# Cross-attention followed by six layers of windowed self-attention and gated feed-forward

A Trainium2 kernel in raw Bass, and a series of changes to it. Each change is traced through the code, then its result is given.

A prologue computes cross-attention for four batches, adds it to the rows of x1 and normalises them into xT. The main part then cuts 24 groups (6 layers of 4 batches) into 192 units, each one token tile of 128 rows and one half of the 16 heads. Every engine runs the same loop of slots, and each stage of a unit is issued a fixed number of slots after the unit's first stage, so several units are in flight. Matmul results pass through the QK banks, SC_BANK and three RING banks taken in turns; ring_made and ring_read count the fills and evictions of each ring bank. The sync engine copies value rows from vs into vw by DMA under two vw_dma semaphores, one for each parity of the unit, and all order between engines comes from explicit semaphore waits.

## The inputs

The reference program's inputs, by name, type and shape:

~~~text
x: float32 [4, 512, 128]
ctx_1024: float32 [4, 77, 128]
g_xattn: float32 [1]
g_ffn: float32 [1]
L0_xattn_Wq: float32 [128, 128]
L0_xattn_bq: float32 [128]
L0_xattn_Wk: float32 [128, 128]
L0_xattn_bk: float32 [128]
L0_xattn_Wv: float32 [128, 128]
L0_xattn_bv: float32 [128]
L0_xattn_Wo: float32 [128, 128]
L0_xattn_bo: float32 [128]
L0_ffn_Wqkv: float32 [6, 128, 3072]
L0_ffn_q_scale: float32 [6, 64]
L0_ffn_k_scale: float32 [6, 64]
L0_ffn_Wo: float32 [6, 1024, 128]
L0_ffn_ln_g: float32 [6, 128]
L0_ffn_ln_b: float32 [6, 128]
L0_ffn_W1: float32 [6, 128, 682]
L0_ffn_b1: float32 [6, 682]
L0_ffn_W2: float32 [6, 341, 128]
L0_ffn_b2: float32 [6, 128]
~~~

## The kernel

This version passes the check below. Parts that the changes do not touch are left out, as marked.

~~~python
from contextlib import ExitStack
import numpy as np
import concourse.bass as bass
from concourse import mybir
F32 = mybir.dt.float32
BF16 = mybir.dt.bfloat16
ALU = mybir.AluOpType
ACT = mybir.ActivationFunctionType
AX = mybir.AxisListType
P = 128
B, N, C = 4, 512, 128
CTX = 77
DEPTH, HEADS, DH, WIN = 6, 16, 64, 32
INNER = HEADS * DH
DFF = 341
TPG = N // P
GROUPS = DEPTH * B
HALVES = 2
UPG = TPG * HALVES
UNITS = GROUPS * UPG
HU = HEADS // HALVES
HP = HU // 2
UW = HU * DH
NW = P // WIN
BLK = [(0, 128), (128, 128), (256, DFF - 256)]
KO = INNER // P
LN_EPS = 1e-5
NORM_MIN = 1e-12
LN_SHIFT = 2.0 ** 16
SLOTS = UNITS + 22
RINGS = 3
HALF = N // 2
VS = 6
def constants():
    f = np.float32
    half = np.arange(0, DH, 2, dtype=f)
    inv_freq = (f(1.0) / f(10000.0) ** (half / f(DH))).astype(f)
    t = np.arange(N, dtype=f)
    freqs = t[:, None] * inv_freq[None, :]
    base = (half + f(0.4 * DH)) / f(1.4 * DH)
    power = (t - f(N // 2)) / f(WIN // 2)
    scale = base[None, :] ** power[:, None]
    inv = f(1.0) / scale
    cos, sin = np.cos(freqs), np.sin(freqs)
    both = lambda a, b: np.concatenate([a, b], 1)
    qk_scale = f(8.0)
    tables = np.concatenate([
        both(cos * scale, cos * scale) * qk_scale, both(-sin * scale, sin * scale) * qk_scale,
        both(cos * inv, cos * inv), both(-sin * inv, sin * inv)], 1).astype(f)
    rope = tables.reshape(TPG, P, 4 * DH).transpose(1, 0, 2)
    ident = np.eye(P, dtype=f)
    i = np.arange(P)[:, None] % WIN
    j = np.arange(2 * WIN)[None, :]
    seen = (j >= i) & (j <= i + WIN)
    first = seen & ((np.arange(P)[:, None] >= WIN) | (j >= WIN))
    mask = np.where(np.stack([first, seen], 1), f(0.0), f(-3.0e38)).astype(f)
    return np.ascontiguousarray(rope), ident, np.ascontiguousarray(mask)
def build(nc, x_in, ctx_in, g_xattn, g_ffn, Wq, bq, Wk, bk, Wv, bv, Wo_x, bo, Wqkv, q_scale, k_scale,
          Wo, ln_g, ln_b, W1, b1, W2, b2, rope_in, mats_in, mask_in, out):
    ctx = ExitStack()
    with ctx:
        def sb(name, shape, dt=F32):
            return ctx.enter_context(nc.sbuf_tensor(name, shape, dt))
        def sem(name):
            return ctx.enter_context(nc.semaphore(name))
        QK = [ctx.enter_context(nc.psum_tensor(f"qk_bank{i}", [P, 2 * UW], F32)) for i in range(2)]
        SC_BANK = ctx.enter_context(nc.psum_tensor("sc_bank", [P, UW], F32))
        RING = [ctx.enter_context(nc.psum_tensor(f"ring_bank{i}", [P, UW], F32)) for i in range(RINGS)]
# ... lines 69 to 84 left out
        dT = sb("dT", [P, N])
        dsq = sb("dsq", [P, N])
        xnT = sb("xnT", [P, N])
        uT = sb("uT", [P, len(BLK), N])
        rstd = sb("rstd", [P, N])
        minus_half = sb("minus_half", [P, TPG])
        sq = sb("sq", [P, 2 * UW])
        qkn = sb("qkn", [P, 2, 2 * UW])
        turned = sb("turned", [P, 2, 4, UW])
        ss = sb("ss", [P, 2 * HU])
        ssm = sb("ssm", [P, 2, 2 * HU])
        lnn = sb("lnn", [P, 2, 2 * HU])
        seed = sb("seed", [P, 2, 2 * HU])
        step = sb("step", [P, 2 * HU])
        rn = sb("rn", [P, 2, 2 * HU])
        shift_back = sb("shift_back", [P, 1])
        norm_min = sb("norm_min", [P, 2 * HU])
        qT = sb("qT", [P, 2, HP, P])
        kB = sb("kB", [P, HALVES * HP, 2, WIN + N])
        vs = sb("vs", [P, VS, 2, HP, DH])
        vw = sb("vw", [P, 2, NW, 2, HP * DH])
        pr = sb("pr", [P, 2, UW])
        pT = sb("pT", [P, 2, HP, P])
        o = sb("o", [P, 2, UW])
        oT = sb("oT", [P, KO, N])
        mx = sb("mx", [P, 2, HU])
# ... lines 111 to 113 left out
        def take(start, groups, width):
            return free[:, start:start + groups * width].rearrange("p (a c) -> p a c", c=width)
# ... lines 116 to 192 left out
        b_rstd = sem("b_rstd")
        b_x = sem("b_x")
        b_xT = sem("b_xT")
        xT_ready = sem("xT_ready")
        ring_made = [sem(f"ring_made{i}") for i in range(RINGS)]
        ring_read = [sem(f"ring_read{i}") for i in range(RINGS)]
        qk_mm = sem("qk_mm")
        sq_done = sem("sq_done")
        ss_done = sem("ss_done")
        ssm_done = sem("ssm_done")
        ln_done = sem("ln_done")
        seed_done = sem("seed_done")
        newton_done = sem("newton_done")
        rn_done = sem("rn_done")
        qn_done = sem("qn_done")
        kn_done = sem("kn_done")
        q_turned = sem("q_turned")
        k_turned = sem("k_turned")
        q_summed = sem("q_summed")
        k_summed = sem("k_summed")
        sc_open = sem("sc_open")
# ... lines 214 to 227 left out
        past = lambda count: max(count, 0)
        def heads(ap, d=DH):
            return ap.rearrange("p (h d) -> p h d", d=d)
        def spread(ap, n):
            return ap.unsqueeze(2).to_broadcast([P, ap.shape[1], n])
        def place(u):
            g, s = u // UPG, u % UPG
            return g, g // B, g % B, s // HALVES, s % HALVES
        def vw_count(u):
            return 16 * sum(2 * NW + (2 if v % UPG >= HALVES else 0) for v in range(u % 2, u + 1, 2))
        turns = {}
        def made(name, i):
            turn = turns[name, i]
            return ring_made[turn % RINGS], turn // RINGS + 1
        def evicted(name, i):
            turn = turns[name, i]
            return ring_read[turn % RINGS], turn // RINGS + 1
        block = ctx.enter_context(nc.Block())
        @block.tensor
        def _(pe):
            pe.wait_ge(mats_dma, 16 * 2)
            pe.wait_ge(wx_dma, 16 * 5)
            for i in range(4):
                mm = pe.transpose(ps[6][:, i * C:(i + 1) * C], wx_in[:, i, :], ident[:, :])
            mm.then_inc(wxT_mm, 1)
            for b in range(B):
                mm = pe.transpose(ps[7][:, b * CTX:(b + 1) * CTX], ctx_sb[:, b, :], ident[0:CTX, 0:CTX])
            mm.then_inc(ctxT_mm, 1)
            pe.wait_ge(wxT_ev, 1)
            for b in range(B):
# ... lines 258 to 261 left out
                if b == 0:
                    pe.wait_ge(ctxT_ev, 1)
                    pe.matmul(ps[7][:, 0:B * CTX], wxT[:, 1, :], ctxT[:, :, :].rearrange("p b s -> p (b s)"),
                              start=True, stop=True).then_inc(kx_mm, 1)
            pe.wait_ge(kx_ev, 1)
            for b in range(B):
                pe.wait_ge(a_xnTev, b + 1)
                pe.matmul(second_bank[b][:, :], wxT[:, 0, :], xnT_x[b], start=True, stop=True).then_inc(a_q, 1)
            for b in range(B):
                pe.wait_ge(a_qev, b + 1)
                for t in range(TPG):
                    mm = pe.matmul(first_bank[b][:, t * P:t * P + CTX], q_x[b][:, t * P:(t + 1) * P], kxT[:, b, :],
                                   start=True, stop=True)
                mm.then_inc(a_sc, 1)
            for b in range(B):
                mm = pe.matmul(ps[7][0:CTX, b * C:(b + 1) * C], ctxT[:, b, :], wxT[:, 2, :], start=True, stop=True)
            mm.then_inc(vx_mm, 1)
            for b in range(B):
                pe.wait_ge(a_pn, b + 1)
                if b == B - 1:
                    pe.wait_ge(vx_ev, 1)
                for t in range(TPG):
                    mm = pe.transpose(second_bank[b][0:CTX, t * P:(t + 1) * P], pr_x[b][:, t, :], ident[:, :])
                mm.then_inc(a_pT, 1)
            for b in range(B):
                pe.wait_ge(a_pTev, b + 1)
                for t in range(TPG):
# ... lines 289 to 298 left out
                for t in range(TPG):
                    mm = pe.matmul(first_bank[b][:, t * P:(t + 1) * P], rT_x[b][:, t * P:(t + 1) * P], wxT[:, 3, :],
                                   start=True, stop=True)
                mm.then_inc(a_y, 1)
            for b in range(B):
                pe.wait_ge(b_x, 4 * b + 4)
                for t in range(TPG):
                    mm = pe.transpose(second_bank[b][:, t * P:(t + 1) * P], x_nat[b][:, t, :], ident[:, :])
                mm.then_inc(b_xT, 1)
            pe.wait_ge(cst_ready, 3)
            pe.matmul(SC_BANK[:, :], mean_w[:, :], rT_x[1], start=True, stop=True).then_inc(sc_open, 1)
            def turn(name, i):
                turns[name, i] = len(turns)
                return turns[name, i]
            def queries_keys(u):
                if not 0 <= u < UNITS:
                    return
                g, layer, b, t, half = place(u)
                if u % UPG == 0 and layer == 0:
                    pe.wait_ge(xT_ready, 2 * (b + 1))
                if u == 1:
                    pe.wait_ge(xT_ready, 4)
                if u % UPG == 0 and layer > 0:
                    pe.wait_ge(*evicted("down", g - B))
                if u % (UPG * B) == 0:
                    pe.wait_ge(w_dma, 16 * 2 * (1 + B * layer))
                pe.wait_ge(qn_done, past(u - 1))
                tok = xT[:, b, t * P:(t + 1) * P]
                for i in range(2):
                    cut = i * INNER + half * UW
                    mm = pe.matmul(QK[u % 2][:, i * UW:(i + 1) * UW], tok, wqkv[:, layer % 2, cut:cut + UW],
                                   start=True, stop=True)
                mm.then_inc(qk_mm, 1)
            def values(u):
                if not 0 <= u < UNITS:
                    return
                g, layer, b, t, half = place(u)
                i = turn("v", u)
                if u == 0:
                    pe.wait_ge(xT_ready, 2 * B)
                cut = 2 * INNER + half * UW
                pe.wait_ge(ring_read[i % RINGS], i // RINGS)
                pe.matmul(RING[i % RINGS][:, :], xT[:, b, t * P:(t + 1) * P], wqkv[:, layer % 2, cut:cut + UW],
                          start=True, stop=True).then_inc(ring_made[i % RINGS], 1)
            def transpose_q(u):
                if not 0 <= u < UNITS:
# ... lines 345 to 362 left out
            def scores(u):
                if not 0 <= u < UNITS:
                    return
                g, layer, b, t, half = place(u)
                pe.wait_ge(mask_done, u + 1)
                pe.wait_ge(*evicted("q", u))
                for k in range(HP):
                    for w in range(NW):
                        c0 = P * t + WIN * w
                        mm = pe.matmul(heads(SC_BANK[WIN * w:WIN * (w + 1), k * P:(k + 1) * P]),
                                       qT[:, u % 2, k, WIN * w:WIN * (w + 1)],
                                       kB[:, HP * half + k, :, c0:c0 + 2 * WIN], start=False, stop=True,
                                       tile_position=(0, WIN * w), skip_group_check=True)
                mm.then_inc(score_mm, 1)
            def transpose_p(u):
                if not 0 <= u < UNITS:
                    return
                i = turn("p", u)
                pe.wait_ge(ring_read[i % RINGS], i // RINGS)
                pe.wait_ge(exp_done, u + 1)
                for k in range(HP):
                    mm = pe.transpose(RING[i % RINGS][:, k * P:(k + 1) * P], pr[:, u % 2, k * P:(k + 1) * P], ident[:, :])
                mm.then_inc(ring_made[i % RINGS], 1)
            def attend(u):
                if not 0 <= u < UNITS:
                    return
                i = turn("pv", u)
                pe.wait_ge(vw_dma[u % 2], vw_count(u))
                pe.wait_ge(ring_read[i % RINGS], i // RINGS)
                pe.wait_ge(*evicted("p", u))
                for k in range(HP):
                    for w in range(NW):
                        mm = pe.matmul(heads(RING[i % RINGS][WIN * w:WIN * (w + 1), k * P:(k + 1) * P]),
                                       pT[:, u % 2, k, WIN * w:WIN * (w + 1)],
                                       vw[:, u % 2, w, :, k * DH:(k + 1) * DH], start=True, stop=True,
                                       tile_position=(0, WIN * w))
                mm.then_inc(ring_made[i % RINGS], 1)
            def transpose_o(u):
                if not 0 <= u < UNITS:
                    return
                i = turn("o", u)
                pe.wait_ge(ring_read[i % RINGS], i // RINGS)
                pe.wait_ge(*evicted("pv", u))
                for k in range(HP):
                    mm = pe.transpose(RING[i % RINGS][:, k * P:(k + 1) * P], o[:, u % 2, k * P:(k + 1) * P], ident[:, :])
                mm.then_inc(ring_made[i % RINGS], 1)
# ... lines 409 to 434 left out
            def mean(g):
                if not 0 <= g < GROUPS:
                    return
                i = turn("mean", g)
                pe.wait_ge(ring_read[i % RINGS], i // RINGS)
                pe.wait_ge(*evicted("y1", g))
                pe.matmul(RING[i % RINGS][:, :], mean_w[:, :], xT[:, g % B, 0:N],
                          start=True, stop=True).then_inc(ring_made[i % RINGS], 1)
            def variance(g):
# ... lines 444 to 448 left out
                pe.matmul(RING[i % RINGS][:, :], mean_w[:, :], dsq[:, :],
                          start=True, stop=True).then_inc(ring_made[i % RINGS], 1)
            def up(name, j, g, k):
                if not 0 <= g < GROUPS:
# ... lines 453 to 456 left out
                pe.matmul(RING[i % RINGS][:, :], w1[:, DFF * j + k * P:DFF * j + (k + 1) * P], xnT[:, :],
                          start=True, stop=True).then_inc(ring_made[i % RINGS], 1)
            def down(g):
                if not 0 <= g < GROUPS:
# ... lines 461 to 472 left out
                i = turn("out", g)
                pe.wait_ge(ring_read[i % RINGS], i // RINGS)
                pe.wait_ge(*evicted("down", g))
                for t in range(TPG):
                    mm = pe.transpose(RING[i % RINGS][:, t * P:(t + 1) * P], xnT[:, t * P:(t + 1) * P], ident[:, :])
                mm.then_inc(ring_made[i % RINGS], 1)
            for n in range(SLOTS):
                g, s = n // UPG, n % UPG
                queries_keys(n)
                attend(n - 5)
                values(n)
                transpose_o(n - 6)
                scores(n - 3)
                transpose_p(n - 4)
                if s == 0:
                    mean(g - 2)
                if s == 2:
                    fold_bias(g - 2)
                if s == 3:
                    up("gate", 1, g - 2, 0)
                    up("gate", 1, g - 2, 2)
                transpose_k(n - 2)
# ... lines 495 to 513 left out
        def _(act):
            act.wait_ge(wxT_mm, 1)
            act.activation(wxT[:, :, :].rearrange("p a c -> p (a c)"), ps[6][:, :], ACT.Copy).then_inc(wxT_ev, 1)
            act.wait_ge(ctxT_mm, 1)
            act.activation(ctxT[:, :, :].rearrange("p b s -> p (b s)"), ps[7][:, 0:B * CTX], ACT.Copy).then_inc(ctxT_ev, 1)
            act.wait_ge(cst_ready, 3)
            act.wait_ge(mats_dma, 16 * 2)
            for b in range(B):
                act.wait_ge(a_xnT, b + 1)
                act.activation(xnT_x[b], first_bank[b][:, :], ACT.Copy).then_inc(a_xnTev, 1)
                if b == 0:
                    act.wait_ge(small_dma, 16 * 6)
                    act.wait_ge(kx_mm, 1)
                    act.activation(kxT[:, :, :].rearrange("p b s -> p (b s)"), ps[7][:, 0:B * CTX], ACT.Identity,
                                   bias=bcol[:, 1:2]).then_inc(kx_ev, 1)
                    act.activation(tg[:, :], gcol[:, :], ACT.Tanh).then_inc(tanh_ready, 1)
            for b in range(B):
                act.wait_ge(a_q, b + 1)
                act.activation(q_x[b], second_bank[b][:, :], ACT.Identity, bias=bcol[:, 0:1]).then_inc(a_qev, 1)
            for b in range(B):
                act.wait_ge(a_sub, b + 1)
                act.activation(pr_x[b], pr_x[b], ACT.Exp, scale=float(C) ** -0.5).then_inc(a_exp, 1)
            for b in range(B):
                act.wait_ge(a_pT, b + 1)
                act.activation(pT_x[b][0:CTX, :], second_bank[b][0:CTX, :], ACT.Copy).then_inc(a_pTev, 1)
            for b in range(B):
                act.wait_ge(a_rT, b + 1)
                act.activation(rT_x[b], second_bank[b][:, :], ACT.Copy).then_inc(a_rTev, 1)
            for b in range(B):
                act.wait_ge(b_xT, b + 1)
                act.activation(xT[0:64, b, 0:N], second_bank[b][0:64, :], ACT.Copy).then_inc(xT_ready, 1)
                act.activation(xT[64:C, b, 1:N + 1], second_bank[b][64:C, :], ACT.Copy).then_inc(xT_ready, 1)
            act.preload_act_table_set("natural_log_exp_and_others")
            act.wait_ge(zero_ready, 2)
            def squares(u):
                if not 0 <= u < UNITS:
                    return
                act.wait_ge(ss_done, u)
                act.wait_ge(qk_mm, u + 1)
                act.activation(sq[:, :], QK[u % 2][:, :], ACT.Square).then_inc(sq_done, 1)
            def copy_v(u):
                if not 0 <= u < UNITS:
                    return
                i = turns["v", u]
                if u >= VS - 2:
                    act.wait_ge(vw_dma[u % 2], vw_count(u - VS + 2))
                act.wait_ge(ring_made[i % RINGS], i // RINGS + 1)
                act.activation(vs[:, u % VS], RING[i % RINGS][:, :].rearrange("p (k h d) -> p h k d", h=2, d=DH),
                               ACT.Copy).then_inc(ring_read[i % RINGS], 1)
            def norm_seed(u):
                if not 0 <= u < UNITS:
                    return
                act.wait_ge(ssm_done, u + 1)
                act.activation(lnn[:, u % 2, :], ssm[:, u % 2, :], ACT.Ln, scale=LN_SHIFT).then_inc(ln_done, 1)
                act.wait_ge(ln_done, u + 1)
                act.activation(seed[:, u % 2, :], lnn[:, u % 2, :], ACT.Exp, bias=shift_back[:, 0:1],
                               scale=-0.5).then_inc(seed_done, 1)
            def copy_qT(u):
                if not 0 <= u < UNITS:
                    return
                i = turns["q", u]
                act.wait_ge(score_mm, past(u - 1))
                act.wait_ge(ring_made[i % RINGS], i // RINGS + 1)
                act.activation(flat(qT[:, u % 2]), RING[i % RINGS][:, :], ACT.Copy).then_inc(ring_read[i % RINGS], 1)
            def copy_kB(u):
                if not 0 <= u < UNITS:
                    return
                g, layer, b, t, half = place(u)
                i = turns["k", u]
                act.wait_ge(ring_made[i % RINGS], i // RINGS + 1)
                for h in range(2):
                    ev = act.activation(kB[64 * h:64 * h + 64, HP * half:HP * half + HP, h, WIN + P * t:WIN + P * t + P],
                                        RING[i % RINGS][64 * h:64 * h + 64, :].rearrange("p (k q) -> p k q", q=P), ACT.Copy)
                ev.then_inc(ring_read[i % RINGS], 1)
            def fill_mask(u):
# ... lines 589 to 593 left out
                act.activation(heads(SC_BANK[:, :]), mask_f[:, min(u % UPG // HALVES, 1), :].unsqueeze(1).to_broadcast(
                    [P, HU, 2 * WIN]), ACT.Copy).then_inc(mask_done, 1)
            def exponentials(u):
                if not 0 <= u < UNITS:
                    return
                act.wait_ge(sub_done, u + 1)
                act.activation(pr[:, u % 2, :], pr[:, u % 2, :], ACT.Exp).then_inc(exp_done, 1)
            def copy_pT(u):
                if not 0 <= u < UNITS:
                    return
                i = turns["p", u]
                if u >= 2:
                    act.wait_ge(*made("pv", u - 2))
                act.wait_ge(ring_made[i % RINGS], i // RINGS + 1)
                act.activation(flat(pT[:, u % 2]), RING[i % RINGS][:, :], ACT.Copy).then_inc(ring_read[i % RINGS], 1)
# ... lines 609 to 619 left out
            def square_d(g):
                if not 0 <= g < GROUPS:
                    return
                act.wait_ge(*evicted("mean", g))
                act.activation(dsq[:, :], dT[:, :], ACT.Square).then_inc(dsq_done, 1)
            def rstd_seed(g):
                if not 0 <= g < GROUPS:
                    return
                act.wait_ge(*evicted("var", g))
                act.activation(rstd[:, :], dsq[:, :], ACT.Ln).then_inc(f_ln, 1)
                act.wait_ge(f_ln, g + 1)
                act.activation(rstd[:, :], rstd[:, :], ACT.Exp, scale=-0.5).then_inc(f_seeded, 1)
                act.wait_ge(f_seeded, g + 1)
                act.activation(xnT[:, :], rstd[:, :], ACT.Square, scale=0.5 ** 0.5).then_inc(f_half, 1)
            def gelu_table(g):
                if 0 <= g < GROUPS:
                    act.preload_act_table(ACT.Gelu)
# ... lines 637 to 639 left out
            def gelu(g, k):
                if not 0 <= g < GROUPS:
                    return
                i, m = turns[f"gate{k}", g], BLK[k][1]
                act.wait_ge(*evicted("fold", g - g % B))
                act.wait_ge(ring_made[i % RINGS], i // RINGS + 1)
                act.activation(uT[0:m, k, :], RING[i % RINGS][0:m, :], ACT.Gelu,
                               bias=b1f[0:m, g // B % 2, 3 + k:4 + k]).then_inc(ring_read[i % RINGS], 1)
            for n in range(SLOTS):
                g, s = n // UPG, n % UPG
                copy_qT(n - 3)
                norm_seed(n - 1)
                if s == 1:
                    square_d(g - 2)
                if s == 3:
                    gelu_table(g - 2)
                copy_v(n)
                copy_oT(n - 6)
                squares(n)
                copy_pT(n - 4)
                if s == 3:
                    gelu(g - 2, 0)
                    gelu(g - 2, 2)
                copy_kB(n - 2)
                if s == 2:
                    rstd_seed(g - 2)
                if s == 3:
                    gelu(g - 2, 1)
                fill_mask(n - 2)
                if s == 3:
                    exp_table(g - 2)
                exponentials(n - 3)
        @block.vector
        def _(dve):
            dve.memset(minus_half[:, :], -0.5).then_inc(cst_ready, 1)
            dve.memset(shift_back[:, :], 0.5 * float(np.log(LN_SHIFT))).then_inc(cst_ready, 1)
            dve.memset(norm_min[:, :], NORM_MIN ** 2)
            dve.memset(mean_w[:, :], 1.0 / C).then_inc(cst_ready, 1)
            dve.memset(xT[64:C, :, 0:1], 0.0)
            dve.memset(kB[:, 0:2, :, :], 0.0).then_inc(zero_ready, 1)
            def statistics(b, src, stat):
                for t in range(TPG):
                    dve.bn_stats(stats_x[b][:, t, :], src(b, t)).then_inc(stat, 1)
                dve.wait_ge(stat, 2 * TPG * b + TPG)
                for t in range(TPG):
                    dve.bn_aggr(mv_x[b][:, t, :], stats_x[b][:, t, :]).then_inc(stat, 1)
            def normalise(b, src, dst, stat, rst, done):
                dve.wait_ge(rst, 2 * b + 2)
                dve.wait_ge(stat, 2 * TPG * b + 2 * TPG)
                for t in range(TPG):
                    dve.tensor_scalar(dst[b][:, t, :], src(b, t), mv_x[b][:, t, 0:1], rstd_x[b][:, t:t + 1],
                                      ALU.subtract, ALU.mult).then_inc(done, 1)
            row = lambda b, t: x1[:, TPG * b + t, :]
            for b in range(B + 1):
# ... lines 694 to 698 left out
            dve.wait_ge(small_dma, 16 * 6)
            dve.wait_ge(tanh_ready, 1)
            dve.tensor_scalar(bo_t, bias_x[:, 1, :], tg[:, 0:1], None, ALU.mult).then_inc(bo_ready, 1)
            for b in range(B):
                dve.wait_ge(a_sc, b + 1)
                sc = heads(first_bank[b][:, :], P)[:, :, 0:CTX]
                dve.tensor_reduce(mx_x[b], sc, AX.X, ALU.max).then_inc(a_mx, 1)
                dve.wait_ge(a_mx, b + 1)
                dve.tensor_tensor(pr_x[b], sc, spread(mx_x[b], CTX), ALU.subtract).then_inc(a_sub, 1)
            dve.wait_ge(vx_mm, 1)
            dve.tensor_tensor(vx[:, :, :], heads(ps[7][0:CTX, :], C),
                              bias_x[0:CTX, 0, :].unsqueeze(1).to_broadcast([CTX, B, C]), ALU.add).then_inc(vx_ev, 1)
            for b in range(B):
                dve.wait_ge(a_exp, b + 1)
                dve.tensor_reduce(rs_x[b], pr_x[b], AX.X, ALU.add).then_inc(a_sum, 1)
                dve.wait_ge(a_sum, b + 1)
                dve.reciprocal(rr_x[b], rs_x[b]).then_inc(a_rec, 1)
                dve.wait_ge(a_rec, b + 1)
                dve.tensor_tensor(pr_x[b], pr_x[b], spread(rr_x[b], CTX), ALU.mult).then_inc(a_pn, 1)
            for b in range(B):
                dve.wait_ge(a_att, b + 1)
                dve.wait_ge(a_xn, 4 * b + 4)
                dve.tensor_tensor(res_x[b], heads(first_bank[b][:, :], P), xn_x[b], ALU.add).then_inc(a_res, 1)
            for b in range(B + 1):
                if b < B:
                    rows = x1[:, TPG * b:TPG * (b + 1), :]
                    dve.wait_ge(a_y, b + 1)
                    dve.wait_ge(bo_added, b + 1)
                    dve.scalar_tensor_tensor(out=rows, in0=heads(first_bank[b][:, :], P), scalar=tg[:, 0:1],
                                             in1=rows, op0=ALU.mult, op1=ALU.add).then_inc(a_x1, 1)
                    dve.wait_ge(a_x1, b + 1)
                    statistics(b, row, b_stat)
                if b > 0:
                    normalise(b - 1, row, x_nat, b_stat, b_rstd, b_x)
            def sum_squares(u):
                if not 0 <= u < UNITS:
                    return
                dve.wait_ge(sq_done, u + 1)
                dve.tensor_reduce(ss[:, :], heads(sq[:, :]), AX.X, ALU.add).then_inc(ss_done, 1)
            def clamp_squares(u):
                if not 0 <= u < UNITS:
                    return
                dve.wait_ge(ss_done, u + 1)
                dve.tensor_tensor(ssm[:, u % 2, :], ss[:, :], norm_min[:, :], ALU.max).then_inc(ssm_done, 1)
            def newton(u):
                if not 0 <= u < UNITS:
                    return
                sd, r = seed[:, u % 2, :], rn[:, u % 2, :]
                dve.wait_ge(seed_done, u + 1)
                dve.scalar_tensor_tensor(out=step[:, :], in0=sd, scalar=-0.5, in1=sd,
                                         op0=ALU.mult, op1=ALU.mult).then_inc(newton_done, 1)
                dve.wait_ge(newton_done, 2 * u + 1)
                dve.tensor_tensor(step[:, :], step[:, :], ssm[:, u % 2, :], ALU.mult).then_inc(newton_done, 1)
                dve.wait_ge(newton_done, 2 * u + 2)
                dve.scalar_tensor_tensor(out=r, in0=step[:, :], scalar=1.5, in1=sd,
                                         op0=ALU.add, op1=ALU.mult).then_inc(rn_done, 1)
            def scale_k(u):
                if not 0 <= u < UNITS:
                    return
                dve.wait_ge(k_turned, past(2 * (u - 1)))
                dve.wait_ge(rn_done, u + 1)
                dve.tensor_tensor(heads(qkn[:, u % 2, UW:]), heads(QK[u % 2][:, UW:]), spread(rn[:, u % 2, HU:], DH),
                                  ALU.mult).then_inc(kn_done, 1)
            def scale_q(u):
                if not 0 <= u < UNITS:
                    return
                dve.wait_ge(q_turned, past(2 * (u - 1)))
                dve.wait_ge(rn_done, u + 1)
                dve.tensor_tensor(heads(qkn[:, u % 2, 0:UW]), heads(QK[u % 2][:, 0:UW]), spread(rn[:, u % 2, 0:HU], DH),
                                  ALU.mult).then_inc(qn_done, 1)
            def maxima(u):
                if not 0 <= u < UNITS:
                    return
                dve.wait_ge(score_mm, u + 1)
                dve.tensor_reduce(mx[:, u % 2, :], heads(SC_BANK[:, :]), AX.X, ALU.max).then_inc(max_done, 1)
            def less_maxima(u):
                if not 0 <= u < UNITS:
                    return
                if u >= 2:
                    dve.wait_ge(*evicted("p", u - 2))
                dve.wait_ge(max_done, u + 1)
                dve.tensor_tensor(heads(pr[:, u % 2, :]), heads(SC_BANK[:, :]), spread(mx[:, u % 2, :], DH),
                                  ALU.subtract).then_inc(sub_done, 1)
            def sum_p(u):
                if not 0 <= u < UNITS:
                    return
                dve.wait_ge(exp_done, u + 1)
                dve.tensor_reduce(rs[:, u % 2, :], heads(pr[:, u % 2, :]), AX.X, ALU.add).then_inc(sum_done, 1)
            def invert_sum(u):
                if not 0 <= u < UNITS:
                    return
                if u >= 2:
                    dve.wait_ge(*evicted("pv", u - 2))
                dve.wait_ge(sum_done, u + 1)
                dve.reciprocal(rr[:, u % 2, :], rs[:, u % 2, :]).then_inc(rec_done, 1)
            def scale_o(u):
                if not 0 <= u < UNITS:
                    return
                if u >= 2:
                    dve.wait_ge(*evicted("o", u - 2))
                i = turns["pv", u]
                dve.wait_ge(rec_done, u + 1)
                dve.wait_ge(ring_made[i % RINGS], i // RINGS + 1)
                dve.tensor_tensor(heads(o[:, u % 2, :]), heads(RING[i % RINGS][:, :]), spread(rr[:, u % 2, :], DH),
                                  ALU.mult).then_inc(ring_read[i % RINGS], 1)
            def add_attention(g, h):
                if not 0 <= g < GROUPS:
                    return
                i = turns[f"y{h}", g]
                low, high = xT[0:64, g % B, HALF * h:HALF * (h + 1)], xT[64:C, g % B, HALF * h + 1:HALF * (h + 1) + 1]
                dve.wait_ge(ring_made[i % RINGS], i // RINGS + 1)
                dve.tensor_tensor(low, low, RING[i % RINGS][0:64, 0:HALF], ALU.add)
                dve.tensor_tensor(high, high, RING[i % RINGS][64:C, 0:HALF], ALU.add).then_inc(ring_read[i % RINGS], 1)
# ... lines 812 to 818 left out
            def centre(g):
                if not 0 <= g < GROUPS:
                    return
                i = turns["mean", g]
                dve.wait_ge(ring_made[i % RINGS], i // RINGS + 1)
                dve.tensor_tensor(dT[:, :], RING[i % RINGS][:, :], xT[:, g % B, 0:N],
                                  ALU.subtract).then_inc(ring_read[i % RINGS], 1)
            def add_eps(g):
                if not 0 <= g < GROUPS:
                    return
                i = turns["var", g]
                dve.wait_ge(ring_made[i % RINGS], i // RINGS + 1)
                dve.tensor_scalar(dsq[:, :], RING[i % RINGS][:, :], LN_EPS, None,
                                  ALU.add).then_inc(ring_read[i % RINGS], 1)
            def rstd_newton(g):
                if not 0 <= g < GROUPS:
                    return
                dve.wait_ge(f_half, g + 1)
                dve.tensor_tensor(dsq[:, :], dsq[:, :], xnT[:, :], ALU.mult).then_inc(f_newton, 1)
                dve.wait_ge(f_newton, g + 1)
                dve.scalar_tensor_tensor(out=rstd[:, :], in0=dsq[:, :], scalar=1.5, in1=rstd[:, :],
                                         op0=ALU.subtract, op1=ALU.mult).then_inc(rstd_done, 1)
            def layer_norm(g):
                if not 0 <= g < GROUPS:
                    return
                dve.wait_ge(rstd_done, g + 1)
                dve.scalar_tensor_tensor(out=xnT[:, :], in0=dT[:, :], scalar=cols[:, g // B, 0:1], in1=rstd[:, :],
                                         op0=ALU.mult, op1=ALU.mult).then_inc(xn_done, 1)
            def gated(g, k):
                if not 0 <= g < GROUPS:
                    return
                i, m = turns[f"a{k}", g], BLK[k][1]
                dve.wait_ge(*evicted(f"gate{k}", g))
                dve.wait_ge(ring_made[i % RINGS], i // RINGS + 1)
                dve.scalar_tensor_tensor(out=uT[0:m, k, :], in0=RING[i % RINGS][0:m, :],
                                         scalar=b1f[0:m, g // B % 2, k:k + 1], in1=uT[0:m, k, :],
                                         op0=ALU.add, op1=ALU.mult).then_inc(ring_read[i % RINGS], 1)
            def add_ffn(g):
                if not 0 <= g < GROUPS:
# ... lines 858 to 864 left out
                dve.scalar_tensor_tensor(out=to[1], in0=RING[i % RINGS][64:C, :], scalar=cols[64:C, layer, 8:9], in1=high,
                                         op0=ALU.add, op1=ALU.add).then_inc(ring_read[i % RINGS], 1)
            def finish(g):
                if not GROUPS - B <= g < GROUPS:
                    return
                i, b = turns["out", g], g % B
                rows = x1[:, TPG * b:TPG * (b + 1), :].rearrange("p t c -> p (t c)")
                dve.wait_ge(ring_made[i % RINGS], i // RINGS + 1)
                dve.scalar_tensor_tensor(out=rows, in0=RING[i % RINGS][:, :], scalar=tg[:, 1:2], in1=rows,
                                         op0=ALU.mult, op1=ALU.add).then_inc(ring_read[i % RINGS], 1)
            for n in range(SLOTS):
                g, s = n // UPG, n % UPG
                sum_p(n - 5)
                newton(n - 2)
                scale_k(n - 2)
                scale_q(n - 2)
                maxima(n - 4)
                invert_sum(n - 5)
                less_maxima(n - 4)
                if s == 1:
                    centre(g - 2)
                if s == 2:
                    add_eps(g - 2)
                if s == 3:
                    add_bias(g - 2)
                if s == 5:
                    gated(g - 2, 2)
                if s == 6:
                    gated(g - 2, 1)
                sum_squares(n - 1)
                if s == 0:
                    add_ffn(g - 3)
                clamp_squares(n - 1)
                if s == 3:
                    add_attention(g - 1, 0)
                    rstd_newton(g - 2)
                if s == 7:
                    add_attention(g - 1, 1)
                if s == 4:
                    gated(g - 2, 0)
                scale_o(n - 5)
                if s == 3:
                    layer_norm(g - 2)
                if s == 1:
                    finish(g - 3)
        @block.gpsimd
        def _(pool):
            pool.memset(cols[:, :, :], 0.0).then_inc(cols_zero, 1)
            pool.memset(w1[:, 2 * DFF:], 0.0).then_inc(w1_pad, 1)
            pool.memset(kB[:, 2:, :, :], 0.0).then_inc(zero_ready, 1)
            pool.wait_ge(cst_ready, 1)
            def inverse_roots(stat, rst):
                for b in range(B):
                    pool.wait_ge(stat, 2 * TPG * b + 2 * TPG)
                    pool.tensor_scalar(vare_x[b], mv_x[b][:, :, 1], LN_EPS, None, ALU.add).then_inc(rst, 1)
                    pool.wait_ge(rst, 2 * b + 1)
                    pool.tensor_tensor(rstd_x[b], vare_x[b], minus_half[:, 0:TPG], ALU.pow).then_inc(rst, 1)
# ... lines 922 to 924 left out
            for t in range(TPG):
                pool.tensor_tensor(tables[:, 0, t, :], rope[:, t, :], scales[:, 0, :], ALU.mult).then_inc(table_ready, 1)
            pool.wait_ge(bo_ready, 1)
            for b in range(B):
                rows = x1[:, TPG * b:TPG * (b + 1), :]
                pool.wait_ge(a_xn, 4 * b + 4)
                pool.tensor_tensor(rows, rows, bo_t.unsqueeze(1).to_broadcast([P, TPG, C]), ALU.add).then_inc(bo_added, 1)
            inverse_roots(b_stat, b_rstd)
            pool.wait_ge(b_xT, B)
# ... lines 934 to 993 left out
        def _(sp):
# ... lines 995 to 1016 left out
                                     s[layer:layer + 1, src:src + n].to_broadcast([P, n])).then_inc(scale_dma, 16)
            layer_scales(0)
            sp.dma_start(wqkv[:, 0, :], Wqkv[0]).then_inc(w_dma, 16)
            sp.dma_start(wo[:, 0, :, :], Wo[0].rearrange("(k p) n -> p k n", p=P)).then_inc(w_dma, 16)
            sp.dma_start(w1[:, 0:2 * DFF], W1[0]).then_inc(w1_dma, 16)
            def second_weights(layer):
                sp.dma_start(w2[:, 0:2, :], W2[layer, 0:2 * P, :].rearrange("(i p) n -> p i n", p=P)).then_inc(w2_dma, 16)
                sp.dma_start(w2[0:DFF - 2 * P, 2, :], W2[layer, 2 * P:DFF, :]).then_inc(w2_dma, 16)
            second_weights(0)
            sp.wait_ge(cols_zero, 1)
            with nc.allow_non_contiguous_dma(reason="a few bias columns"):
                sp.dma_start(cols[:, :, 0], ln_g.rearrange("l p -> p l")).then_inc(cols_dma, 16)
                sp.dma_start(cols[:, :, 1], ln_b.rearrange("l p -> p l")).then_inc(cols_dma, 16)
                sp.dma_start(cols[:, :, 8], b2.rearrange("l p -> p l")).then_inc(cols_dma, 16)
                for half in range(2):
                    for i, (r, m) in enumerate(BLK):
                        sp.dma_start(cols[0:m, :, 2 + 3 * half + i],
                                     b1[:, DFF * half + r:DFF * half + r + m].rearrange("l p -> p l")
                                     ).then_inc(cols_dma, 16)
            def v_copies(u):
# ... lines 1037 to 1046 left out
                for h in range(2):
                    for w in range(NW):
                        if w > 0:
                            sp.dma_start(vw[64 * h:64 * h + 64, k, w, h, :],
                                         rows(src[WIN * (w - 1):WIN * (w + 1), h])).then_inc(vw_dma[k], 16)
                            continue
                        sp.dma_start(vw[64 * h + WIN:64 * h + 64, k, w, h, :],
                                     rows(src[0:WIN, h])).then_inc(vw_dma[k], 16)
                        if s >= HALVES:
                            sp.dma_start(vw[64 * h:64 * h + WIN, k, w, h, :],
                                         rows(vs[P - WIN:P, (u - 2) % VS, h])).then_inc(vw_dma[k], 16)
            def next_projections(g):
                if not 0 <= g < GROUPS - B:
# ... lines 1060 to 1096 left out
_INS = ["x", "ctx_1024", "g_xattn", "g_ffn", "L0_xattn_Wq", "L0_xattn_bq", "L0_xattn_Wk", "L0_xattn_bk", "L0_xattn_Wv",
        "L0_xattn_bv", "L0_xattn_Wo", "L0_xattn_bo", "L0_ffn_Wqkv", "L0_ffn_q_scale", "L0_ffn_k_scale", "L0_ffn_Wo",
        "L0_ffn_ln_g", "L0_ffn_ln_b", "L0_ffn_W1", "L0_ffn_b1", "L0_ffn_W2", "L0_ffn_b2"]
def kernel(**inputs):
# ... lines 1101 to 1108 left out
    for name, a in given:
        arrays[f"in_{name}_dram"] = a
        args.append(nc.dram_tensor(f"in_{name}_dram", a.shape, _mybir.dt.from_np(a.dtype), kind="ExternalInput").ap())
    out = nc.dram_tensor("out_0_dram", (B, N, C), _mybir.dt.float32, kind="ExternalOutput").ap()
# ... lines 1113 to 1116 left out
~~~

## The check

Each version is built for the chip and then run in the instruction-level simulator with its race detector on. The run must end, and the outputs must be finite and agree with the reference within bounds. A version can fail by a data race (a PSUM bank conflict among them), a semaphore race, a deadlock, NaN or inf, wrong values, a read of memory that it has not written, or a refusal by the build. The simulator fills memory that was never written with NaN and refuses most reads of bytes that still belong to an earlier tile.

## Change 1, to the kernel above

This one passes the check and is taken as given; some later changes start from it.

~~~diff
--- before.py
+++ after.py
@@ -245,6 +245,11 @@
         block = ctx.enter_context(nc.Block())
         @block.tensor
         def _(pe):
+            def warm(n):
+                for _ in range(n):
+                    pe.matmul(ps[5][:, 0:P], mean_w[:, :], mean_w[:, :], start=True, stop=True)
+            pe.wait_ge(cst_ready, 3)
+            warm(13)
             pe.wait_ge(mats_dma, 16 * 2)
             pe.wait_ge(wx_dma, 16 * 5)
             for i in range(4):
@@ -276,6 +281,8 @@
             for b in range(B):
                 mm = pe.matmul(ps[7][0:CTX, b * C:(b + 1) * C], ctxT[:, b, :], wxT[:, 2, :], start=True, stop=True)
             mm.then_inc(vx_mm, 1)
+            pe.wait_ge(a_sub, B - 1)
+            warm(6)
             for b in range(B):
                 pe.wait_ge(a_pn, b + 1)
                 if b == B - 1:
@@ -305,7 +312,6 @@
                 for t in range(TPG):
                     mm = pe.transpose(second_bank[b][:, t * P:(t + 1) * P], x_nat[b][:, t, :], ident[:, :])
                 mm.then_inc(b_xT, 1)
-            pe.wait_ge(cst_ready, 3)
             pe.matmul(SC_BANK[:, :], mean_w[:, :], rT_x[1], start=True, stop=True).then_inc(sc_open, 1)
             def turn(name, i):
                 turns[name, i] = len(turns)
~~~

## Change 2, on top of change 1

This one passes the check and is taken as given; some later changes start from it.

~~~diff
--- before.py
+++ after.py
@@ -485,10 +485,10 @@
             for n in range(SLOTS):
                 g, s = n // UPG, n % UPG
                 queries_keys(n)
+                values(n)
                 attend(n - 5)
-                values(n)
+                scores(n - 3)
                 transpose_o(n - 6)
-                scores(n - 3)
                 transpose_p(n - 4)
                 if s == 0:
                     mean(g - 2)
@@ -562,7 +562,7 @@
                     return
                 i = turns["v", u]
                 if u >= VS - 2:
-                    act.wait_ge(vw_dma[u % 2], vw_count(u - VS + 2))
+                    act.wait_ge(vw_dma[(u - VS + 2) % 2], vw_count(u - VS + 2))
                 act.wait_ge(ring_made[i % RINGS], i // RINGS + 1)
                 act.activation(vs[:, u % VS], RING[i % RINGS][:, :].rearrange("p (k h d) -> p h k d", h=2, d=DH),
                                ACT.Copy).then_inc(ring_read[i % RINGS], 1)
@@ -661,12 +661,12 @@
                     gelu_table(g - 2)
                 copy_v(n)
                 copy_oT(n - 6)
-                squares(n)
                 copy_pT(n - 4)
                 if s == 3:
                     gelu(g - 2, 0)
                     gelu(g - 2, 2)
                 copy_kB(n - 2)
+                squares(n)
                 if s == 2:
                     rstd_seed(g - 2)
                 if s == 3:
@@ -880,7 +880,6 @@
                                          op0=ALU.mult, op1=ALU.add).then_inc(ring_read[i % RINGS], 1)
             for n in range(SLOTS):
                 g, s = n // UPG, n % UPG
-                sum_p(n - 5)
                 newton(n - 2)
                 scale_k(n - 2)
                 scale_q(n - 2)
@@ -888,6 +887,7 @@
                 invert_sum(n - 5)
                 less_maxima(n - 4)
                 if s == 1:
+                    finish(g - 3)
                     centre(g - 2)
                 if s == 2:
                     add_eps(g - 2)
@@ -908,11 +908,12 @@
                     add_attention(g - 1, 1)
                 if s == 4:
                     gated(g - 2, 0)
+                if s != 3:
+                    sum_p(n - 4)
                 scale_o(n - 5)
                 if s == 3:
                     layer_norm(g - 2)
-                if s == 1:
-                    finish(g - 3)
+                    sum_p(n - 4)
         @block.gpsimd
         def _(pool):
             pool.memset(cols[:, :, :], 0.0).then_inc(cols_zero, 1)
~~~

## Change 3, on top of change 2

~~~diff
--- before.py
+++ after.py
@@ -30,7 +30,7 @@
 SLOTS = UNITS + 22
 RINGS = 3
 HALF = N // 2
-VS = 6
+VS = 7
 def constants():
     f = np.float32
     half = np.arange(0, DH, 2, dtype=f)
@@ -91,14 +91,14 @@
         sq = sb("sq", [P, 2 * UW])
         qkn = sb("qkn", [P, 2, 2 * UW])
         turned = sb("turned", [P, 2, 4, UW])
-        ss = sb("ss", [P, 2 * HU])
-        ssm = sb("ssm", [P, 2, 2 * HU])
-        lnn = sb("lnn", [P, 2, 2 * HU])
+        ss = sb("ss", [P, 2, 2 * HU])
+        lnn = sb("lnn", [P, 2 * HU])
         seed = sb("seed", [P, 2, 2 * HU])
+        half_sq = sb("half_sq", [P, 2, 2 * HU])
         step = sb("step", [P, 2 * HU])
         rn = sb("rn", [P, 2, 2 * HU])
         shift_back = sb("shift_back", [P, 1])
-        norm_min = sb("norm_min", [P, 2 * HU])
+        floor = sb("floor", [P, 2])
         qT = sb("qT", [P, 2, HP, P])
         kB = sb("kB", [P, HALVES * HP, 2, WIN + N])
         vs = sb("vs", [P, VS, 2, HP, DH])
@@ -199,9 +199,7 @@
         qk_mm = sem("qk_mm")
         sq_done = sem("sq_done")
         ss_done = sem("ss_done")
-        ssm_done = sem("ssm_done")
-        ln_done = sem("ln_done")
-        seed_done = sem("seed_done")
+        seed_part = sem("seed_part")
         newton_done = sem("newton_done")
         rn_done = sem("rn_done")
         qn_done = sem("qn_done")
@@ -569,11 +567,15 @@
             def norm_seed(u):
                 if not 0 <= u < UNITS:
                     return
-                act.wait_ge(ssm_done, u + 1)
-                act.activation(lnn[:, u % 2, :], ssm[:, u % 2, :], ACT.Ln, scale=LN_SHIFT).then_inc(ln_done, 1)
-                act.wait_ge(ln_done, u + 1)
-                act.activation(seed[:, u % 2, :], lnn[:, u % 2, :], ACT.Exp, bias=shift_back[:, 0:1],
-                               scale=-0.5).then_inc(seed_done, 1)
+                above, sd = lnn[:, :], seed[:, u % 2, :]
+                act.wait_ge(ss_done, u + 1)
+                act.activation(above, ss[:, u % 2, :], ACT.Relu, bias=floor[:, 0:1]).then_inc(seed_part, 1)
+                act.wait_ge(seed_part, 4 * u + 1)
+                act.activation(above, above, ACT.Ln, bias=floor[:, 1:2], scale=LN_SHIFT).then_inc(seed_part, 1)
+                act.wait_ge(seed_part, 4 * u + 2)
+                act.activation(sd, above, ACT.Exp, bias=shift_back[:, 0:1], scale=-0.5).then_inc(seed_part, 1)
+                act.wait_ge(seed_part, 4 * u + 3)
+                act.activation(half_sq[:, u % 2, :], sd, ACT.Square, scale=0.5 ** 0.5).then_inc(seed_part, 1)
             def copy_qT(u):
                 if not 0 <= u < UNITS:
                     return
@@ -679,7 +681,8 @@
         def _(dve):
             dve.memset(minus_half[:, :], -0.5).then_inc(cst_ready, 1)
             dve.memset(shift_back[:, :], 0.5 * float(np.log(LN_SHIFT))).then_inc(cst_ready, 1)
-            dve.memset(norm_min[:, :], NORM_MIN ** 2)
+            dve.memset(floor[:, 0:1], -NORM_MIN ** 2)
+            dve.memset(floor[:, 1:2], LN_SHIFT * NORM_MIN ** 2)
             dve.memset(mean_w[:, :], 1.0 / C).then_inc(cst_ready, 1)
             dve.memset(xT[64:C, :, 0:1], 0.0)
             dve.memset(kB[:, 0:2, :, :], 0.0).then_inc(zero_ready, 1)
@@ -740,24 +743,16 @@
                 if not 0 <= u < UNITS:
                     return
                 dve.wait_ge(sq_done, u + 1)
-                dve.tensor_reduce(ss[:, :], heads(sq[:, :]), AX.X, ALU.add).then_inc(ss_done, 1)
-            def clamp_squares(u):
-                if not 0 <= u < UNITS:
-                    return
-                dve.wait_ge(ss_done, u + 1)
-                dve.tensor_tensor(ssm[:, u % 2, :], ss[:, :], norm_min[:, :], ALU.max).then_inc(ssm_done, 1)
+                dve.tensor_reduce(ss[:, u % 2, :], heads(sq[:, :]), AX.X, ALU.add).then_inc(ss_done, 1)
             def newton(u):
                 if not 0 <= u < UNITS:
                     return
-                sd, r = seed[:, u % 2, :], rn[:, u % 2, :]
-                dve.wait_ge(seed_done, u + 1)
-                dve.scalar_tensor_tensor(out=step[:, :], in0=sd, scalar=-0.5, in1=sd,
-                                         op0=ALU.mult, op1=ALU.mult).then_inc(newton_done, 1)
-                dve.wait_ge(newton_done, 2 * u + 1)
-                dve.tensor_tensor(step[:, :], step[:, :], ssm[:, u % 2, :], ALU.mult).then_inc(newton_done, 1)
-                dve.wait_ge(newton_done, 2 * u + 2)
-                dve.scalar_tensor_tensor(out=r, in0=step[:, :], scalar=1.5, in1=sd,
-                                         op0=ALU.add, op1=ALU.mult).then_inc(rn_done, 1)
+                dve.wait_ge(seed_part, 4 * u + 4)
+                dve.scalar_tensor_tensor(out=step[:, :], in0=ss[:, u % 2, :], scalar=NORM_MIN ** 2, in1=half_sq[:, u % 2, :],
+                                         op0=ALU.max, op1=ALU.mult).then_inc(newton_done, 1)
+                dve.wait_ge(newton_done, u + 1)
+                dve.scalar_tensor_tensor(out=rn[:, u % 2, :], in0=step[:, :], scalar=1.5, in1=seed[:, u % 2, :],
+                                         op0=ALU.subtract, op1=ALU.mult).then_inc(rn_done, 1)
             def scale_k(u):
                 if not 0 <= u < UNITS:
                     return
@@ -900,7 +895,6 @@
                 sum_squares(n - 1)
                 if s == 0:
                     add_ffn(g - 3)
-                clamp_squares(n - 1)
                 if s == 3:
                     add_attention(g - 1, 0)
                     rstd_newton(g - 2)
~~~

The change replaces clamp_squares with Relu and Ln biases from floor, computes half_sq on the scalar engine, shortens newton and sets VS to 7. Two things are to be checked: whether the attention scores keep their sign when newton multiplies step minus 1.5 by seed, and whether ss, lnn, seed and half_sq are overwritten only after their last readers under the seed_part and ss_done waits.

newton(u) first writes step as max(ss, NORM_MIN ** 2) times half_sq, and half_sq is half of seed squared by `scale=0.5 ** 0.5` under Square. The second instruction gives (step - 1.5) * seed, the former reciprocal norm negated. One newton fills all 2 * HU columns of rn; scale_q reads 0:HU and scale_k reads HU:, so q and k of every unit are both negated. Rotation and transposition are linear and a score multiplies one q by one k, so the signs cancel.

sum_squares(u + 2) rewrites its half of ss behind newton(u), which waited for seed_part at 4u + 4, and behind scale_k(u), which waited for rn_done. Both readers of ss are then done. norm_seed(u + 2) waits for ss_done at u + 3, raised after that, so seed and half_sq are free too. The single lnn is rewritten for u + 1 behind Square(u), which waited for 4u + 3, so Exp has read it.

With VS = 7, copy_v tests vw_dma[(u - 5) % 2] at vw_count(u - 5), covering units u - 7 and u - 5, the readers of the slot.

Verdict: it passes the check.

Result: the version passed the check.

## Change 4, on top of change 1

~~~diff
--- before.py
+++ after.py
@@ -725,11 +725,11 @@
                 dve.wait_ge(a_att, b + 1)
                 dve.wait_ge(a_xn, 4 * b + 4)
                 dve.tensor_tensor(res_x[b], heads(first_bank[b][:, :], P), xn_x[b], ALU.add).then_inc(a_res, 1)
+            dve.wait_ge(tanh_ready, 1)
             for b in range(B + 1):
                 if b < B:
                     rows = x1[:, TPG * b:TPG * (b + 1), :]
                     dve.wait_ge(a_y, b + 1)
-                    dve.wait_ge(bo_added, b + 1)
                     dve.scalar_tensor_tensor(out=rows, in0=heads(first_bank[b][:, :], P), scalar=tg[:, 0:1],
                                              in1=rows, op0=ALU.mult, op1=ALU.add).then_inc(a_x1, 1)
                     dve.wait_ge(a_x1, b + 1)
~~~

The change removes the vector engine's wait on bo_added before it updates the rows of x1 and adds one wait on tanh_ready before that loop. Two things are to be checked: whether gpsimd's addition of bo_t to each group of x1 rows finishes before scalar_tensor_tensor uses them, and whether tg is complete when that instruction reads it.

gpsimd's `pool.tensor_tensor(rows, rows, ...)` adds bo_t in place to each of the four row groups of x1, 512 elements a partition, and raises bo_added once a group. These additions stand behind four multiplications for tables on its queue. The vector engine's scalar_tensor_tensor takes the same rows as in1 and as out. Inside the loop its remaining wait is a_y at b + 1, which the tensor engine raises after matmuls of rT_x[b] with wxT[:, 3, :] into first_bank[b]. Nothing that the tensor engine has waited for by then follows gpsimd's addition, so a_y carries no word of it.

tg is written by `act.activation(tg[:, :], gcol[:, :], ACT.Tanh).then_inc(tanh_ready, 1)`. The vector engine already waits for tanh_ready at 1 before it makes bo_t, so tg is complete and the added wait passes at once. It does not order gpsimd's addition.

For b = 0 the vector engine may therefore read x1 before or during gpsimd's write. If gpsimd has read those rows before the vector engine writes them and its own write lands last, the attention term in those rows is lost. This is a data race on x1.

Verdict: it fails with a data race.

Result: the version failed with a data race.

~~~text
RaceCondition: Single-core race (core 0)
READ(x1) without proper synchronization with prior op WRITE(x1) which is Pool instruction #21, but this READ is only synchronized with Pool instructions through #16.
Prior Instruction I-26398 :  PL TensorTensor wait:S[a_xn]>=4 out=[dt.float32@x1_set:[[2048, 128], [1, 512]]] in=[dt.float32@x1_set:[[2048, 128], [1, 512]], dt.float32@rstd_set+256:[[512, 128], [0, 4], [1, 128]]] op=AluOpType.add  update:S[bo_added]++1
[cut]
~~~

## Change 5, on top of change 2

~~~diff
--- before.py
+++ after.py
@@ -30,7 +30,7 @@
 SLOTS = UNITS + 22
 RINGS = 3
 HALF = N // 2
-VS = 6
+VS = 7
 def constants():
     f = np.float32
     half = np.arange(0, DH, 2, dtype=f)
@@ -725,11 +725,11 @@
                 dve.wait_ge(a_att, b + 1)
                 dve.wait_ge(a_xn, 4 * b + 4)
                 dve.tensor_tensor(res_x[b], heads(first_bank[b][:, :], P), xn_x[b], ALU.add).then_inc(a_res, 1)
+            dve.wait_ge(tanh_ready, 1)
             for b in range(B + 1):
                 if b < B:
                     rows = x1[:, TPG * b:TPG * (b + 1), :]
                     dve.wait_ge(a_y, b + 1)
-                    dve.wait_ge(bo_added, b + 1)
                     dve.scalar_tensor_tensor(out=rows, in0=heads(first_bank[b][:, :], P), scalar=tg[:, 0:1],
                                              in1=rows, op0=ALU.mult, op1=ALU.add).then_inc(a_x1, 1)
                     dve.wait_ge(a_x1, b + 1)
@@ -880,6 +880,7 @@
                                          op0=ALU.mult, op1=ALU.add).then_inc(ring_read[i % RINGS], 1)
             for n in range(SLOTS):
                 g, s = n // UPG, n % UPG
+                sum_p(n - 5)
                 newton(n - 2)
                 scale_k(n - 2)
                 scale_q(n - 2)
~~~

The change sets VS to 7, drops the wait on bo_added in favour of one on tanh_ready, and adds a call sum_p(n - 5) while the calls sum_p(n - 4) stay. Two things are to be checked: whether gpsimd's additions to x1 finish before the vector engine updates those rows, and whether sum_done at u + 1 means that every write of rs which invert_sum(u) must follow is complete.

gpsimd adds bo_t to the rows of x1 in place and signals each of the four groups with bo_added. The vector engine's scalar_tensor_tensor takes the same rows as in1 and out. Its remaining waits are tanh_ready, raised by the scalar engine's Tanh and already met before bo_t was made, and a_y, raised after matmuls of rT_x[b] and wxT[:, 3, :]. Neither carries the addition to x1. For b = 0 the read of x1 can come before or during gpsimd's write, which is a data race in the prologue.

sum_p now runs twice a unit, in slot u + 4 as sum_p(n - 4) and in slot u + 5 as sum_p(n - 5), and each run raises sum_done. Ahead of the second run the count is (u + 1) + u, so invert_sum(u) does not wait for that second write of rs. In slot 196 sum_p(191) and invert_sum(191) follow each other directly, a same-engine read after write that the Trainium skill's VectorE page calls unsafe. That second fault lies in the slot loop, so the race on x1 is met first.

Verdict: it fails with a data race.

Result: the version failed with a data race.

~~~text
RaceCondition: Single-core race (core 0)
READ(x1) without proper synchronization with prior op WRITE(x1) which is Pool instruction #21, but this READ is only synchronized with Pool instructions through #16.
Prior Instruction I-26781 :  PL TensorTensor wait:S[a_xn]>=4 out=[dt.float32@x1_set:[[2048, 128], [1, 512]]] in=[dt.float32@x1_set:[[2048, 128], [1, 512]], dt.float32@rstd_set+256:[[512, 128], [0, 4], [1, 128]]] op=AluOpType.add  update:S[bo_added]++1
[cut]
~~~
